# A change to a kernel

A Trainium2 kernel in raw Bass. Each change is traced through the code before it is run; then its result is given, and at the end why.

## The inputs

The reference program's inputs, by name, type and shape:

~~~text
L0_attn_x: float32 [2, 512, 256]
L0_attn_Wq: float32 [256, 256]
L0_attn_bq: float32 [256]
L0_attn_Wk: float32 [256, 256]
L0_attn_bk: float32 [256]
L0_attn_Wv: float32 [256, 256]
L0_attn_bv: float32 [256]
L0_ffn_gate_w: float32 [64, 256]
L0_ffn_w_gate_up: float32 [64, 352, 256]
L0_ffn_w_down: float32 [64, 256, 176]
L0_ffn_ws_gate_up: float32 [704, 256]
L0_ffn_ws_down: float32 [256, 352]
~~~

## The kernel

This version passes the check below. Parts that the changes do not touch are left out, as marked.

~~~python
from contextlib import ExitStack
import concourse.bass as bass
from concourse import mybir
P = 128
T, H = 1024, 256
NC = T // P
E, TOPK, F = 64, 6, 176
FS = 352
HEADS, D = 8, 32
HG = P // D
NG = H // P
SEQ_CHUNKS = 4
ROW = H + E
EXTRA = 1
TILES = E + EXTRA
RING = 16
# ... lines 17 to 22 left out
KS_SLOT = 2
BIG = 3.0e38
UNCHOSEN = 4096.0
SKIP = 4096
# ... lines 27 to 37 stand in the diff
WARM_UP = 14
PACE = 3
LOOP_PACE = 2
C16 = {}
_at = 0
for _n, _w in (("tri", P), ("ones", P), ("place", 240), ("tok", NC * E), ("tokc", NC)):
    C16[_n] = (_at, _at + _w)
    _at += _w
C16W = _at
def build(nc, x, wq, wkv, bq, bkv, gate, sgu, sdn, w1, w2, c32, c16, out):
    f32, f16, i32 = mybir.dt.float32, mybir.dt.float16, mybir.dt.int32
# ... lines 49 to 54 left out
    with ExitStack() as ctx:
        def sb(name, shape, dt=f32):
            return ctx.enter_context(nc.sbuf_tensor(name, shape, dt))
        def sem(name):
            return ctx.enter_context(nc.semaphore(name))
        k32 = sb("k32", [P, C32W])
        k16 = sb("k16", [P, C16W], f16)
        def c_32(n):
            return k32[:, C32[n][0]:C32[n][1]]
        def c_16(n):
            return k16[:, C16[n][0]:C16[n][1]]
        ident = c_32("ident")
        def slab(name, words):
            return sb(name, [P, words])
        def view(s, at, *dims, dt=f32):
            n = 1
            for d in dims:
                n *= d
            v = s[:, at:at + n * mybir.dt.size(dt) // 4]
            if dt != f32:
                v = v.bitcast(dt)
            names = "abcd"[:len(dims)]
            return v.rearrange(f"p ({' '.join(names)}) -> p {' '.join(names)}", **dict(zip(names, dims)))
        tab_slab = slab("tab_slab", NC * ROW)
        tab = view(tab_slab, 0, NC, ROW)
        x_again = view(tab_slab, 0, NC, H)
        x_slab = slab("x_slab", NC * H)
        x_sb = view(x_slab, 0, NC, H)
        qT = view(x_slab, 0, NG, T)
# ... lines 84 to 88 left out
        early_w = slab("early_w", 3 * NG * H)
        wq_sb = view(early_w, 0, NG, H)
        wkv_sb = view(early_w, NG * H, NG, 2 * H)
        bq_sb = sb("bq_sb", [P, NG])
        bkv_sb = sb("bkv_sb", [P, 2 * H])
        sdn_sb = sb("sdn_sb", [P, 3, H])
        LG = NC * (E + 2)
        NE = NC * E
        route = slab("route", 2 * LG + 2 * NE)
        lg = view(route, 0, NC, E + 2)
        lgm = view(route, LG, NC, E + 2)
        ex = view(route, 2 * LG, NC, E)
        exm = view(route, 2 * LG + NE, NC, E)
        rank_i = sb("rank_i", [P, NE], i32)
        digits = slab("digits", AHEAD * ROW)
        lo_i = view(digits, 0, NE, dt=i32)
        hi_i = view(digits, NE, NE, dt=i32)
        lo_h = view(digits, 2 * NE, NE, dt=f16)
        hi_h = view(digits, 2 * NE + NE // 2, NE, dt=f16)
# ... lines 108 to 115 stand in the diff
        sm = sb("sm", [P, 4, NC])
        chosen = sb("chosen", [P, NC, E], f16)
        zero = sb("zero", [P, H])
        silu_try = sb("silu_try", [P, 1])
# ... lines 120 to 140 left out
        with nc.sbuf_tensor("w1_ring", [P, RING * W1C], f32) as ring:
            w1_sb = view(ring, 0, RING, W1C)
# ... lines 143 to 145 left out
        qsT = sb("qsT", [P, NG, T])
        kT = sb("kT", [P, NG, T])
        sact_hi, sact_lo = sb("sact_hi", [P, 3, T]), sb("sact_lo", [P, 3, T])
        sdn_hi = sb("sdn_hi", [P, 3, H])
        pT = sb("pT", [P, 4, HG * P])
        end_of_ring = slab("end_of_ring", RING * W1C - 2 * NG * T - 6 * T - 3 * H - 4 * HG * P)
        with nc.sbuf_tensor("first_w2_slots", [P, FIRST_LOADS * H], f32), \
                nc.sbuf_tensor("wkv_lo", [P, NG, 2 * H], f32) as wkv_lo:
            pass
        w2_slab = slab("w2_slab", RING * H)
# ... lines 156 to 161 stand in the diff
        xT, xT_lo = xT_both[:, 0:2, :], xT_both[:, 2:4, :]
        wkv_hi = xT_both.rearrange("p (k a) h -> p k (a h)", k=NG)
        sdn_lo = xT_both[:, 0:3, :]
        sg = sb("sg", [P, 2, F])
        act_slab = slab("act_slab", 8 * P)
        act = view(act_slab, 0, 2, 2 * P)
        aT = view(act_slab, 4 * P, 2, 2 * P)
        half_sum = view(act_slab, 0, TOPK // 2, H)
        total = view(act_slab, TOPK // 2 * H, H)
# ... lines 171 to 174 left out
        kv = sb("kv", [P, NC, 2 * H])
        with nc.sbuf_tensor("one_hots", [P, 24 * NE // 2], f32) as hots:
            lo_hot = view(hots, 0, NC * 8, 16, 8, dt=f16)
            hi_hot = view(hots, 16 * NE // 2, 8, NC, E, dt=f16)
        w_split = slab("w_split", 6 * 4 * F)
        w_hi = view(w_split, 0, 4, 4 * F)
        w_lo = view(w_split, 4 * 4 * F, 2, 4 * F)
# ... lines 182 to 188 stand in the diff
        ident_in = sem("ident_in")
        c16_in = sem("c16_in")
        c32_in = sem("c32_in")
        gate_in = sem("gate_in")
        wq_in = sem("wq_in")
        wkv_in = sem("wkv_in")
        bias_in = sem("bias_in")
# ... lines 196 to 214 left out
        kv_ps, kv_sb = sem("kv_ps"), sem("kv_sb")
# ... lines 216 to 221 left out
        y_ps, y_sb = sem("y_ps"), sem("y_sb")
# ... lines 223 to 230 left out
        late_in = sem("late_in")
        x_again_in = sem("x_again_in")
        sgu_ps, stmp_sb = sem("sgu_ps"), sem("stmp_sb")
        kvb_ready, qs_ready, ks_ready = sem("kvb_ready"), sem("qs_ready"), sem("ks_ready")
        prod_sb, shi_sb, slo_sb = sem("prod_sb"), sem("shi_sb"), sem("slo_sb")
        sdn_hi_ready, sdn_lo_ready = sem("sdn_hi_ready"), sem("sdn_lo_ready")
        kT_ps, kT_a, kT_v = sem("kT_ps"), sem("kT_a"), sem("kT_v")
# ... lines 238 to 243 stand in the diff
        out_v = out.rearrange("(c p) h -> p c h", p=P)
        resid_v = resid[0:T, :].rearrange("(c p) h -> p c h", p=P)
        table_v = table.rearrange("(c p) h -> p c h", p=P)
        def rr(ap):
            return ap.bitcast(mybir.dt.float32r)
# ... lines 249 to 261 left out
        def _(sp):
            for n in range(4):
                sp.dma_start(x_sb[:, 2 * n:2 * n + 2, :], x_v[:, 2 * n:2 * n + 2, :]).then_inc(x_in[n], 16)
            sp.dma_start(k32[:, 0:P], c32[:, 0:P]).then_inc(ident_in, 16)
            sp.dma_start(gate_sb[:], gate).then_inc(gate_in, 16)
            sp.dma_start(wq_sb[:], wq).then_inc(wq_in, 16)
            sp.dma_start(bq_sb[:], bq).then_inc(bias_in, 16)
            sp.dma_start(bkv_sb[:], bkv.partition_broadcast(P)).then_inc(bias_in, 16)
            sp.dma_start(k16[:], c16).then_inc(c16_in, 16)
            sp.dma_start(wkv_sb[:], wkv).then_inc(wkv_in, 16)
            sp.dma_start(k32[:, P:C32_LATE], c32[:, P:C32_LATE]).then_inc(c32_in, 16)
# ... lines 273 to 296 left out
                    sp.dma_start(w2_sb[:, s, :], w2[bass.ds(e, 1), :, :].rearrange("a p c -> p (a c)"))\
                        .then_inc(w_in[s], 16)
            late = [(sdn_sb[:, 0:2, :], sdn[0:2 * P, :].rearrange("(c p) h -> p c h", p=P), shared_in),
                    (sdn_sb[0:FS - 2 * P, 2, :], sdn[2 * P:FS, :], shared_in)]
# ... lines 301 to 306 stand in the diff
                if n < EXTRA:
                    sp.wait_ge(ov_expert_ready, n + 1)
                    e = sp.value_load(ov_e[0:1, n:n + 1], min_val=0, max_val=E - 1)
                    sp.dma_start(w1_sb[:, n, :], w1[bass.ds(e, 1), :, :].rearrange("a p c -> p (a c)"))\
# ... lines 311 to 313 left out
                elif n - EXTRA < len(late):
                    dst, src, done = late[n - EXTRA]
                    sp.dma_start(dst, src).then_inc(done, 16)
            sp.wait_ge(ov_ready, 1)
            n_ov = sp.value_load(ov_n[0:1, 0:1], min_val=0, max_val=E - 1)
            with sp.If(n_ov > 0):
                with sp.Fori(0, n_ov) as j:
                    sp.wait_ge(y_ps, j + TILES)
# ... lines 322 to 329 left out
            sp.wait_ge(resid_done, n_ov * 16 + 32)
            sp.sem_inc(sp_waited, 1)
            for n in range(2):
# ... lines 333 to 339 stand in the diff
        def _(pool):
            nc.gpsimd.memset(zero[:], 0.0).then_inc(zero_ready, 1)
            nc.gpsimd.memset(silu_try[:], 0.0).then_inc(silu_zero, 1)
# ... lines 343 to 345 left out
            G = nc.gpsimd
            for k in range(NG):
                pool.wait_ge(xhi_ready, k + 1)
                G.tensor_tensor(rr(xn_lo[k][:]), xnT[:, k, :], xn_hi[:, k, :], ALU.subtract).then_inc(xlo_ready, 1)
            pool.wait_ge(wkv_hi_ready, 1)
            G.tensor_tensor(rr(wkv_lo[:]), wkv_sb[:], wkv_hi, ALU.subtract).then_inc(wkv_lo_ready, 1)
            pool.wait_ge(chosen_ready, 1)
            pool.wait_ge(ex_ready, NC)
            G.tensor_tensor(exm[:], ex[:], chosen[:], ALU.mult).then_inc(exm_ready, 1)
# ... lines 355 to 361 left out
            G.tensor_tensor(tab[:, :, H:ROW], exm[:], bc(sm[:, 3, :], [P, NC, E]), ALU.mult).then_inc(comb_ready, 1)
# ... lines 363 to 387 left out
                pool.sem_inc(pool_waited, 1)
                gather(k % AHEAD)
            fetch(0, 0)
# ... lines 391 to 408 stand in the diff
                with pool.Fori(0, n_ov) as j:
                    pool.wait_ge(ov_idx_ready, j + 1)
                    pool.sem_inc(pool_waited, 1)
# ... lines 412 to 417 left out
                    pool.sem_inc(pool_waited, 1)
                    pool.indirect_dma_start(
                        out=resid, out_offset=bass.IndirectOffsetOnAxis(ap=ov_idx[:, 1:2], axis=0),
# ... lines 421 to 432 stand in the diff
                pool.wait_ge(y_out[b], y_stores(b))
            for c in range(NC):
                gather_parts(c)
        @block.scalar
        def _(act_e):
            act_e.wait_ge(var_ready, 1)
            nc.scalar.activation(rs[:, 1, :], rs[:, 0, :], ACT.Sqrt).then_inc(std_ready, 1)
            for n in range(2):
                act_e.wait_ge(xnT_ps, n + 1)
                nc.scalar.copy(xnT[:, 0, n * 512:(n + 1) * 512], ps[n][:]).then_inc(xnT_a, 1)
            for k, ready in enumerate((xnT_a, xnT_v)):
                act_e.wait_ge(ready, 2)
                nc.scalar.copy(rr(xn_hi[:, k, :]), xnT[:, k, :]).then_inc(xhi_ready, 1)
            act_e.wait_ge(wkv_in, 16)
            nc.scalar.copy(rr(wkv_hi), wkv_sb[:]).then_inc(wkv_hi_ready, 1)
            act_e.wait_ge(shifted_ready, 1)
# ... lines 449 to 451 left out
            act_e.wait_ge(bias_in, 32)
            for n in range(4):
                if n == 2:
                    act_e.wait_ge(exm_ready, 1)
                    for c in range(NC):
                        nc.scalar.activation(lgm[:, c, 0:E], exm[:, c, :], ACT.Identity,
                                             accum_out=sm[:, 1, c:c + 1]).then_inc(sums_ready, 1)
                act_e.wait_ge(q_ps, n + 1)
                nc.scalar.activation(qT[:, n // 2, (n % 2) * 512:(n % 2 + 1) * 512], ps[n % 2][:], ACT.Identity,
                                     bias=bq_sb[:, n // 2:n // 2 + 1]).then_inc(q_sb, 1)
            act_e.wait_ge(silu_zero, 1)
            nc.scalar.activation(silu_try[:], silu_try[:], ACT.Silu)
            def split_w(i, k):
                t = i * RING + k
                act_e.wait_ge(w_in[k % RING], i * 32 + 32 * (k // RING + 1))
                if not (isinstance(t, int) and t < 4):
                    act_e.wait_ge(gu_ps, t - 3)
                nc.scalar.copy(rr(w_hi[:, k % 4, :]), w1_sb[:, k % RING, 0:4 * F]).then_inc(whi_sb, 1)
            def evac_xT(t, k):
                act_e.wait_ge(xT_ps, t + 1)
                if not (isinstance(t, int) and t < 2):
                    act_e.wait_ge(gu_ps, t - 1)
                nc.scalar.copy(rr(xT[:, k % 2, :]), ps[k % 2][:, 0:H]).then_inc(xT_sb, 1)
            def silu(t, k):
                act_e.wait_ge(gu_ps, t + 1)
                if not (isinstance(t, int) and t < 2):
                    act_e.wait_ge(act_sb, t - 1)
                nc.scalar.activation(sg[:, k % 2, :], ps[2 + k % 2][:, 0:F], ACT.Silu).then_inc(sg_sb, 1)
            def evac_aT(t, k):
                act_e.wait_ge(aT_ps, t + 1)
                if not (isinstance(t, int) and t < 2):
                    act_e.wait_ge(y_ps, t - 1)
                nc.scalar.copy(aT[:, k % 2, :], ps[4 + k % 2][:, 0:2 * P]).then_inc(aT_sb, 1)
            def evac_y(t, k, first):
                act_e.wait_ge(y_ps, t + 1)
                if not first:
                    act_e.wait_ge(y_out[k % Y_BUFS], (t - k) * (16 // Y_BUFS) + 16 * (k // Y_BUFS))
                nc.scalar.copy(y[:, k % Y_BUFS, :], ps[6 + k % 2][:, 0:H]).then_inc(y_sb, 1)
            for c in range(NC):
                act_e.wait_ge(kv_ps, c + 1)
                nc.scalar.copy(kv[:, c, :], ps[c % 4][:]).then_inc(kv_sb, 1)
                if c == NC - 3:
                    act_e.wait_ge(diag_ps, 1)
# ... lines 495 to 513 left out
            with act_e.Fori(0, E // RING - 1) as i:
# ... lines 515 to 520 left out
            act_e.wait_ge(ov_ready, 1)
            n_ov = act_e.value_load(ov_n[0:1, 0:1], min_val=0, max_val=E - 1)
            with act_e.If(n_ov > 0):
                with act_e.Fori(0, n_ov) as j:
                    act_e.wait_ge(ov_w_in, j * 32 + 32)
                    nc.scalar.copy(rr(w_hi[:, 0, :]), w1_sb[:, 0, 0:4 * F]).then_inc(whi_sb, 1)
                    act_e.wait_ge(xT_ps, j + (TILES + 1))
                    nc.scalar.copy(rr(xT[:, 0, :]), ps[0][:, 0:H]).then_inc(xT_sb, 1)
                    act_e.wait_ge(gu_ps, j + (TILES + 1))
                    nc.scalar.activation(sg[:, 0, :], ps[2][:, 0:F], ACT.Silu).then_inc(sg_sb, 1)
                    act_e.wait_ge(aT_ps, j + (TILES + 1))
                    nc.scalar.copy(aT[:, 0, :], ps[4][:, 0:2 * P]).then_inc(aT_sb, 1)
                    act_e.wait_ge(y_ps, j + (TILES + 1))
                    act_e.wait_ge(y_out[0], y_stores(0))
                    act_e.wait_ge(resid_done, j * 16 + 32)
                    nc.scalar.copy(y[:, 0, :], ps[6][:, 0:H]).then_inc(y_sb, 1)
            act_e.wait_ge(y_ps, n_ov + TILES)
            act_e.wait_ge(shared_in, 64)
            last = FS - 2 * P
            nc.scalar.copy(rr(sdn_hi[:, 0:2, :]), sdn_sb[:, 0:2, :]).then_inc(sdn_hi_ready, 1)
            nc.scalar.copy(rr(sdn_hi[0:last, 2, :]), sdn_sb[0:last, 2, :]).then_inc(sdn_hi_ready, 1)
            def high_product(n):
                rows_n = P if n % 3 < 2 else last
                act_e.wait_ge(prod_sb, n + 1)
                nc.scalar.copy(rr(sact_hi[0:rows_n, n % 3, (n // 3) * 512:(n // 3 + 1) * 512]),
                               sprod[0:rows_n, n % 2, :]).then_inc(shi_sb, 1)
            for n in range(6):
                act_e.wait_ge(sgu_ps, n + 1)
                if n >= 2:
                    act_e.wait_ge(prod_sb, n - 1)
                rows_n = P if n % 3 < 2 else last
                nc.scalar.activation(stmp[0:rows_n, n % 2, :], ps[(n % 2) * 2][0:rows_n, :], ACT.Silu)\
                    .then_inc(stmp_sb, 1)
                if n >= 1:
                    high_product(n - 1)
                if n in (3, 4):
                    half = n - 3
# ... lines 558 to 563 stand in the diff
            def link(ins):
                step[0] += 1
                ins.then_inc(dve_step, 1)
                dve.wait_ge(dve_step, step[0])
# ... lines 568 to 572 left out
            link(ins)
            for c in range(NC):
                ins = V.bn_aggr(mv[:, c, :], stats[:, c, :])
            link(ins)
            V.tensor_scalar(rs[:, 0, :], mv[:, :, 1], 1e-5, None, ALU.add).then_inc(var_ready, 1)
            dve.wait_ge(std_ready, 1)
            link(V.reciprocal(rs[:, 2, :], rs[:, 1, :]))
            link(V.tensor_tensor(rs[:, 3, :], rs[:, 2, :], rs[:, 2, :], ALU.mult))
            link(V.scalar_tensor_tensor(rs[:, 3, :], rs[:, 3, :], -0.5, rs[:, 0, :], ALU.mult, ALU.mult))
            link(V.scalar_tensor_tensor(rs[:, 2, :], rs[:, 3, :], 1.5, rs[:, 2, :], ALU.add, ALU.mult))
            for c in range(NC):
                V.tensor_scalar(tab[:, c, 0:H], x_sb[:, c, :], mv[:, c, 0:1], rs[:, 2, c:c + 1],
                                ALU.subtract, ALU.mult).then_inc(xn_ready, 1)
# ... lines 586 to 593 left out
            link(V.tensor_copy(lg[:, :, 0:E], ps[4][:].rearrange("p (c e) -> p c e", e=E)))
            for c in range(NC):
                ins = V.max(top8[:, c, :], lg[:, c, 0:E])
            link(ins)
            link(V.tensor_scalar(neg_max[:], top8[:, :, 0], -1.0, None, ALU.mult))
# ... lines 599 to 602 left out
            link(ins)
# ... lines 604 to 606 left out
            link(V.scalar_tensor_tensor(rank_i[:], chosen[:].rearrange("p c e -> p (c e)"), -UNCHOSEN, ps[5][:],
                                        ALU.mult, ALU.add))
            V.tensor_scalar(lo_i[:], rank_i[:], 15, None, ALU.bitwise_and)
            link(V.tensor_scalar(hi_i[:], rank_i[:], 4, None, ALU.arith_shift_right))
# ... lines 611 to 614 left out
            for b in range(8):
                V.scalar_tensor_tensor(hi_hot[:, b, :, :].rearrange("p c e -> p (c e)"), hi_h[:],
                                       float(b) - UNCHOSEN / 16, c_16("tok"), ALU.is_equal, ALU.mult)
            dve.wait_ge(sums_ready, NC)
            link(V.reciprocal(sm[:, 2, :], sm[:, 0, :]))
            link(V.tensor_tensor(sm[:, 1, :], sm[:, 1, :], sm[:, 2, :], ALU.mult))
            link(V.tensor_scalar(sm[:, 1, :], sm[:, 1, :], 1e-20, None, ALU.add))
            link(V.reciprocal(sm[:, 3, :], sm[:, 1, :]))
            V.tensor_tensor(sm[:, 3, :], sm[:, 3, :], sm[:, 2, :], ALU.mult).then_inc(share_ready, 1)
# ... lines 624 to 629 left out
            V.tensor_tensor(diag[:].rearrange("p g b e -> p (g b) e"), ps[7][:].rearrange("p (gb e) -> p gb e", e=8),
                            c_32("mask8").unsqueeze(1).to_broadcast([P, 64, 8]), ALU.mult).then_inc(diag_ready, 1)
# ... lines 632 to 643 left out
            V.tensor_scalar(ov_n[:], ov[0:1, 1, E - 1:E], float(-EXTRA), 0.0, ALU.add, ALU.max).then_inc(ov_ready, 1)
            V.tensor_tensor(ov[:, 2, :], ov[:, 1, :], ov[:, 0, :], ALU.subtract).then_inc(counts_read, 1)
            dve.wait_ge(counts_read, 1)
            def gate_up(t, k, comb):
# ... lines 648 to 650 left out
                V.scalar_tensor_tensor(act[:, k % 2, 0:F], ps[2 + k % 2][:, F:2 * F], comb, sg[:, k % 2, :],
                                       ALU.mult, ALU.mult).then_inc(act_sb, 1)
            def w_low(t, k):
# ... lines 654 to 656 left out
                V.tensor_tensor(rr(w_lo[:, k % 2, :]), w1_sb[:, k % RING, 0:4 * F], w_hi[:, k % 4, :],
                                ALU.subtract).then_inc(wlo_sb, 1)
# ... lines 659 to 666 left out
                chained(V.tensor_tensor(ov[:, 3, :], ov_one[:, n, :], c_32("iota_e"), ALU.mult))
# ... lines 668 to 682 left out
            def hot_half(n):
                part, shape = slice(n * (NC // 2), (n + 1) * (NC // 2)), [P, NC // 2, P]
                return V.tensor_tensor(ov_hot[:, part, :], c_32("iota_s").unsqueeze(1).to_broadcast(shape),
                                       bc(ov_adj[:, part], shape), ALU.is_equal)
# ... lines 687 to 698 left out
                chained(V.scalar_tensor_tensor(key_move[:], ov[:, 2, :], float(P), c_32("slot_x"), ALU.mult,
                                               ALU.subtract))
# ... lines 701 to 703 left out
                chained(V.tensor_tensor(key[:], key[:], c_32("slot_e").unsqueeze(1).to_broadcast([P, NC, E]), ALU.add))
# ... lines 705 to 722 left out
            def expert_dve(t, k, first=False, last=False):
                ahead = not (last and k >= RING + EXTRA - 2)
                if ahead:
                    w_low(t + 2, k + 2)
                if last and k >= RING - 1:
                    if k < RING + EXTRA - 1:
                        j = k - (RING - 1)
                        dve.wait_ge(sg_sb, E + j + 1)
                        extra_weight((k + 1) % AHEAD, j, link)
# ... lines 732 to 736 left out
                nxt = fetched_at(k) if last else k
# ... lines 738 to 743 left out
            for k in range(4):
                expert_dve(k, k, first=True)
                if k in pieces_at:
                    piece, n = pieces_at[k]
                    piece(n, link)
# ... lines 749 to 751 left out
            for k in range(4, RING + EXTRA):
# ... lines 753 to 755 left out
                expert_dve(E - RING + k, k, last=True)
                if k in pieces_at:
                    piece, n = pieces_at[k]
                    piece(n, link)
            n_ov = dve.value_load(ov_n[0:1, 0:1], min_val=0, max_val=E - 1)
            def ov_body(j):
# ... lines 762 to 770 left out
                V.tensor_scalar(ov_t[:, 0:1], lst, 0.0, float(SKIP + 1), ALU.is_equal, ALU.mult)
                olink(V.tensor_scalar(ov_t[:, 1:2], lst, 0.0, c_32("padrow"), ALU.is_equal, ALU.mult))
                dve.wait_ge(resid_done, j * 16 + 32)
                V.scalar_tensor_tensor(ov_idx[:, 0:1], lst, -1.0, ov_t[:, 0:1], ALU.add, ALU.add)
                V.scalar_tensor_tensor(ov_idx[:, 1:2], lst, -1.0, ov_t[:, 1:2], ALU.add, ALU.add)\
# ... lines 776 to 781 left out
                V.scalar_tensor_tensor(act[:, 0, 0:F], ps[2][:, F:2 * F], ov_s[:, 4:5], sg[:, 0, :],
                                       ALU.mult, ALU.mult).then_inc(act_sb, 1)
                assert count[0] == OV_LINKS, count
            OV_LINKS = 14
# ... lines 786 to 792 stand in the diff
                cols = slice((n // 3) * 512, (n // 3 + 1) * 512)
                dve.wait_ge(shi_sb, n + 1)
                V.tensor_tensor(rr(sact_lo[0:rows_n, n % 3, cols]), sprod[0:rows_n, n % 2, :],
                                sact_hi[0:rows_n, n % 3, cols], ALU.subtract).then_inc(slo_sb, 1)
            def scale_q(g):
                V.tensor_tensor(qsT[:, g, :].rearrange("p (c i) -> p c i", i=P),
                                qT[:, g, :].rearrange("p (c i) -> p c i", i=P),
                                c_32("qscale")[:, g * P:(g + 1) * P].unsqueeze(1).to_broadcast([P, NC, P]),
                                ALU.mult).then_inc(qs_ready, 1)
            def sum_parts(c):
                slot = c % SUM_CHUNKS
                dve.wait_ge(parts_in[slot], 16 * TOPK * (c // SUM_CHUNKS + 1))
                if c >= 1:
                    dve.wait_ge(total_ready, c)
                V.tensor_tensor(half_sum[:], part_sb[slot][:, 0:TOPK // 2, :], part_sb[slot][:, TOPK // 2:TOPK, :],
                                ALU.add).then_inc(parts_read, 1)
                dve.wait_ge(parts_read, c + 1)
                link(V.tensor_tensor(half_sum[:, 0, :], half_sum[:, 0, :], half_sum[:, 1, :], ALU.add))
                V.tensor_tensor(total[:], half_sum[:, 0, :], half_sum[:, 2, :], ALU.add).then_inc(total_ready, 1)
                if c == 0:
                    dve.wait_ge(x_again_in, 32)
# ... lines 814 to 841 stand in the diff
                if n == 0:
                    dve.wait_ge(resid_done, n_ov * 16 + 32)
                    for b in range(Y_BUFS):
                        dve.wait_ge(y_out[b], y_stores(b))
                if n >= 2:
# ... lines 847 to 894 stand in the diff
            mm = nc.tensor.matmul
            pe.wait_ge(zero_ready, 1)
            for _ in range(WARM_UP):
                mm(ps[7][:, 0:H], zero[:, 0:P], zero[:], start=True, stop=True)
            pe.wait_ge(ident_in, 16)
            for c in range(NC):
                pe.wait_ge(xn_ready, c + 1)
                for k in range(NG):
                    ins = nc.tensor.transpose(ps[2 * k + c // 4][:, (c % 4) * P:(c % 4 + 1) * P],
                                              tab[:, c, k * P:(k + 1) * P], ident)
# ... lines 905 to 907 left out
            for c in range(NC):
                pe.wait_ge(xnT_a, c // 4 + 1)
                pe.wait_ge(xnT_v, c // 4 + 1)
                for k in range(NG):
                    ins = mm(ps[4][:, c * E:(c + 1) * E], xnT[:, k, c * P:(c + 1) * P], gate_sb[:, k, :],
# ... lines 913 to 915 left out
            def q_unit(m):
# ... lines 917 to 919 left out
                for k in range(NG):
                    ins = mm(ps[m % 2][:], wq_sb[:, k, g * P:(g + 1) * P], xnT[:, k, n * 512:(n + 1) * 512],
# ... lines 922 to 927 left out
            mm(ps[5][:], c_16("tri"), chosen[:].rearrange("p c e -> p (c e)"), start=True, stop=False)
            for c in range(NC - 1):
                ins = mm(ps[5][:, (c + 1) * E:].rearrange("p (c e) -> p c e", e=E), c_16("ones"),
                   chosen[:, c:c + 1, :].to_broadcast([P, NC - 1 - c, E]), start=False, stop=(c == NC - 2))
            ins.then_inc(rank_ps, 1)
            for c in range(NC):
                ins = mm(ps[6][:, 0:E], c_16("ones"), chosen[:, c, :], start=(c == 0), stop=(c == NC - 1))
# ... lines 935 to 940 left out
            def kv_chunk(c):
                if c >= 4:
                    pe.wait_ge(kv_sb, c - 3)
                part = slice(c * P, (c + 1) * P)
                for k in range(NG):
                    passes = ((xn_hi[:, k, part], wkv_hi), (xn_lo[k][:, part], wkv_hi), (xn_hi[:, k, part], wkv_lo))
                    for n, (a, b) in enumerate(passes):
                        ins = mm(ps[c % 4][:], rr(a), rr(b[:, k, :]), start=(k == 0 and n == 0),
# ... lines 949 to 953 left out
            for g in range(8):
                for c in range(NC):
                    ins = mm(ps[7][:, g * 64:(g + 1) * 64], lo_hot[:, c * 8 + g, :, :].rearrange("p a e -> p (a e)"),
# ... lines 957 to 960 left out
            for b in range(8):
                lo = C16["place"][0] + 112 - 16 * b
                ins = mm(ps[4][:, 0:E], k16[:, lo:lo + P], diag[:, :, b, :], start=(b == 0), stop=(b == 7))
# ... lines 964 to 1000 left out
            def down(t, k, slot, listed=None):
# ... lines 1002 to 1007 left out
                mm(ps[6 + k % 2][:, 0:H], aT[:, k % 2, 0:P], w1_sb[:, slot, 4 * F:W1C], start=True, stop=False)
                mm(ps[6 + k % 2][:, 0:H], aT[0:F2, k % 2, P:2 * P], w2_sb[0:F2, slot, :],
                   start=False, stop=True).then_inc(y_ps, 1)
            pe.wait_ge(kv_sb, NC)
# ... lines 1012 to 1048 left out
            for m in range(6):
                n, f = m // 3, m % 3
                fw = P if f < 2 else FS - 2 * P
                if m in (3, 4):
                    if m == 3:
                        pe.wait_ge(kvb_ready, NC)
                        pe.wait_ge(y_sb, n_ov + TILES)
                    half = m - 3
                    for c in range(4 * half, 4 * half + 4):
                        for g in range(NG):
                            ins = nc.tensor.transpose(ps[4 + 2 * g + half][:, (c % 4) * P:(c % 4 + 1) * P],
                                                      kv[:, c, g * P:(g + 1) * P], ident)
                    ins.then_inc(kT_ps, 1)
                if m >= 2:
                    pe.wait_ge(prod_sb, m - 1)
                else:
                    pe.wait_ge(y_sb, TILES)
                for o in range(2):
                    for k in range(NG):
                        ins = mm(ps[(m % 2) * 2 + o][0:fw, :], sgu_sb[:, k, o * FS + f * P:o * FS + f * P + fw],
                                 xnT[:, k, n * 512:(n + 1) * 512], start=(k == 0), stop=(k == NG - 1))
                ins.then_inc(sgu_ps, 1)
            def scores(c):
                if c >= 1:
                    pe.wait_ge(p_sb, 2 * c)
                for g in range(NG):
                    at = g * P
                    for h in range(HG):
                        rows_h = slice(h * D, (h + 1) * D)
# ... lines 1078 to 1118 stand in the diff
                        at = g * P + h * D
# ... lines 1120 to 1125 stand in the diff
    betas = np.linspace(np.log2(1.0 / 32.0), np.log2(1.0 / 512.0), HEADS).astype(np.float32)
    g = (np.float32(1.0) - np.exp2(betas).astype(np.float32)).astype(np.float64)
    a = {}
    a["ident"] = np.eye(P)
    a["mask8"] = (p[:, None] % 8 == np.arange(8)[None, :])
    a["padrow"] = (T + 1 + p)[:, None]
    a["iota_e"] = np.tile(np.arange(E), (P, 1))
    a["slot_e"] = np.tile(np.arange(E) * P + UNCHOSEN + 1, (P, 1))
# ... lines 1134 to 1146 stand in the diff
    b["place"] = (np.arange(240)[None, :] - 112 == p[:, None] // 8)
    tok = np.arange(NC)[None, :] * P + p[:, None] + 1
    b["tok"] = np.repeat(tok, E, axis=1)
    b["tokc"] = tok
    c16 = np.concatenate([np.asarray(b[n], np.float16) for n in C16], 1)
    return c32, c16
def kernel(**inputs):
    import numpy as np
    import concourse.bacc as bacc
    from concourse.bass_utils import run_bass_kernel_spmd
    v = {n.replace("L0_attn_", "").replace("L0_ffn_", ""): np.asarray(a) for n, a in inputs.items()}
    def halves(w):
        return np.ascontiguousarray(w.reshape(NG, P, -1).transpose(1, 0, 2))
    c32, c16 = _constants()
    gu = v["w_gate_up"].transpose(0, 2, 1).reshape(E, NG, P, 2 * F).transpose(0, 2, 1, 3).reshape(E, P, NG * 2 * F)
    dn = v["w_down"].transpose(0, 2, 1)
    arrays = {
        "x": v["x"].reshape(T, H),
        "wq": halves(v["Wq"]),
        "wkv": halves(np.concatenate([v["Wk"], v["Wv"]], 1)),
        "bq": np.ascontiguousarray(v["bq"].reshape(NG, P).T),
        "bkv": np.concatenate([v["bk"], v["bv"]]),
        "gate": halves(v["gate_w"].T),
        "sgu": halves(v["ws_gate_up"].T),
        "sdn": np.ascontiguousarray(v["ws_down"].T),
        "w1": np.ascontiguousarray(np.concatenate([gu, dn[:, 0:F1, :]], 2)),
        "w2": np.ascontiguousarray(dn[:, F1:F, :]),
        "c32": c32,
# ... lines 1175 to 1179 left out
    out = nc.dram_tensor("out", (T, H), mybir.dt.float32, kind="ExternalOutput").ap()
    build(nc, *args, out)
    r = run_bass_kernel_spmd(nc, [{f"in_{n}": a for n, a in arrays.items()}], core_ids=[0])
    return r.results[0]["out"].reshape(2, T // 2, H)
~~~

## The check

Each version is built for the chip and then run in the instruction-level simulator with its race detector on. The run must end, and the outputs must be finite and agree with the reference within bounds. A version can fail by a data race, a semaphore race, a deadlock, NaN or inf, wrong values, a read of memory that it has not written, or a refusal by the build. The simulator fills memory that was never written with NaN and refuses most reads of bytes that still belong to an earlier tile. The race detector takes semaphore waits and drains, with what follows from them, as order. Queue order serves between TensorE's matmuls and transposes, except in the row-tile case below; on another engine it does not order a compute instruction's write after an earlier compute instruction's read, whatever the distance. It also counts as data races, when nothing orders them, two engines on one PSUM bank and 32-partition quadrant, reads included; two matmuls from different row tiles of one tiling mode into one bank and quadrant; and two Pool instructions in which different Q7 cores both read or both write the same 16 partitions, the cores being counted from each operand's start partition. A wait on an engine's compute instruction covers its earlier compute instructions. Most reads of SBUF or PSUM bytes last written under another tensor's name are refused, padding included.

## Change 1, to the kernel above

~~~diff
--- before.py
+++ after.py
@@ -27,11 +27,11 @@
 SUM_CHUNKS = 5
 C32 = {}
 _at = 0
-for _n, _w in (("ident", P), ("mask8", 8), ("padrow", 1), ("iota_e", E), ("slot_e", E), ("slot_x", E), ("iota_s", P), ("gc", NG), ("bdmask", P), ("kscale", H), ("qscale", NG * P), ("decay", HEADS * P)):
+for _n, _w in (("ident", P), ("mask8", 8), ("padrow", 1), ("iota_e", E), ("slot_e", E), ("slot_x", E), ("iota_s", P), ("grow", 2 * NG), ("qscale", NG * P), ("decay", HEADS * P)):
     C32[_n] = (_at, _at + _w)
     _at += _w
 C32W = _at
-C32_LATE = C32["gc"][0]
+C32_LATE = C32["grow"][0]
 LATE = 4
 AHEAD = 8
 FIRST_LOADS = 12
@@ -108,8 +108,7 @@
         ov_sel = view(route, NE, NC, E)
         key = view(route, 0, NC, E)
         ov_hot = view(route, 2 * NE, NC, P, dt=f16)
-        state = view(route, 0, 2, NG, P)
-        st_t = view(route, 3 * NE, P)
+        state = view(route, 0, SEQ_CHUNKS - 1, NG, P)
         rank_f = sb("rank_f", [P, NE])
         top8 = sb("top8", [P, NC, 8])
         neg_max = sb("neg_max", [P, NC])
@@ -156,6 +155,8 @@
         w2_sb = view(w2_slab, 0, RING, H)[0:F2]
         ks = view(w2_slab, KS_SLOT * H, NC, H)
         stmp = view(w2_slab, (KS_SLOT + NC) * H, 2, 512)
+        o_slots = (0, 1, KS_SLOT + NC + 4, KS_SLOT + NC + 5, *range(KS_SLOT + NC, KS_SLOT + NC + 4))
+        o_parts = [w2_slab[:, n * H:(n + 1) * H] for n in o_slots]
         gcol = sb("gcol", [P, AHEAD], i32)
         rows = view(digits, 0, AHEAD, ROW)
         xT_both = sb("xT_both", [P, 4, H])
@@ -182,7 +183,7 @@
         part_sb = [view(early_w, 0, TOPK, H), view(w_split, 0, TOPK, H), view(w_split, TOPK * H, TOPK, H),
                    view(end_of_ring, 0, TOPK, H), view(digits, 0, TOPK, H)]
         sgu_sb = sb("sgu_sb", [P, NG, 2 * FS])
-        res = sb("res", [P, 2, H])
+        kscale = sb("kscale", [P, (SEQ_CHUNKS - 1) * H])
         banks = ctx.enter_context(nc.psum_tensor("ps", [P, 8, 512], f32))
         ps = [banks[:, b, :] for b in range(8)]
         x_in = [sem(f"x_in{n}") for n in range(4)]
@@ -238,6 +239,7 @@
         s_ps, p_sb = sem("s_ps"), sem("p_sb")
         o_ps, st_ps, st_sb = sem("o_ps"), sem("st_ps"), sem("st_sb")
         total_ready, x_sum, res_sb, last_in = sem("total_ready"), sem("x_sum"), sem("res_sb"), sem("last_in")
+        o_sb, state_zero = sem("o_sb"), sem("state_zero")
         out_done = [sem("out_done0"), sem("out_done1")]
         sp_waited, pool_waited = sem("sp_waited"), sem("pool_waited")
         x_v = x.rearrange("(c p) h -> p c h", p=P)
@@ -301,6 +303,7 @@
             late += [(sgu_sb[:, n, :], sgu[:, n, :], shared_in) for n in range(NG)]
             half = (C32_LATE + C32W) // 2
             late += [(k32[:, lo:hi], c32[:, lo:hi], late_in) for lo, hi in ((C32_LATE, half), (half, C32W))]
+            late.append((kscale[:], c32[:, C32W:], late_in))
             for n in range(RING + EXTRA):
                 t = E - RING + n
                 store_tile(t, t, routed[t * P:(t + 1) * P, :])
@@ -333,7 +336,7 @@
                 sp.dma_start(x_again[:, 4 * n:4 * n + 4, :], resid_v[:, 4 * n:4 * n + 4, :]).then_inc(x_again_in, 16)
             for c in range(NC):
                 sp.wait_ge(res_sb, c + 1)
-                sp.dma_start(out_v[:, c, :], res[:, c % 2, :]).then_inc(out_done[c % 2], 16)
+                sp.dma_start(out_v[:, c, :], x_again[:, c, :]).then_inc(out_done[c % 2], 16)
             for k in range(2):
                 sp.wait_ge(out_done[k], 16 * (NC // 2))
         @block.gpsimd
@@ -391,18 +394,27 @@
             with pool.Fori(0, E // RING - 1) as i:
                 for k in range(1, RING + 1):
                     fetch(i * RING + k, k)
+            def bias_kv(c):
+                G.tensor_tensor(kv[:, c, :], kv[:, c, :], bkv_sb[:], ALU.add).then_inc(kvb_ready, 1)
+            def scale_k(c):
+                m = c % SEQ_CHUNKS
+                pool.wait_ge(y_ps, E - RING + KS_SLOT + c + 1)
+                G.tensor_tensor(ks[:, c, :], kv[:, c, 0:H], kscale[:, m * H:(m + 1) * H], ALU.mult)\
+                    .then_inc(ks_ready, 1)
             for k in range(1, RING + EXTRA + 1):
                 if fetched_at(k) is not None:
                     fetch(E - RING + fetched_at(k), fetched_at(k))
-            pool.wait_ge(kv_sb, NC)
-            pool.wait_ge(bias_in, 32)
-            for c in range(NC):
-                G.tensor_tensor(kv[:, c, :], kv[:, c, :], bkv_sb[:], ALU.add).then_inc(kvb_ready, 1)
-            pool.wait_ge(late_in, 32)
-            pool.wait_ge(kvb_ready, NC)
-            for c in range(NC):
-                pool.wait_ge(y_ps, E - RING + KS_SLOT + c + 1)
-                G.tensor_tensor(ks[:, c, :], kv[:, c, 0:H], c_32("kscale"), ALU.mult).then_inc(ks_ready, 1)
+                if k == 2:
+                    pool.wait_ge(kv_sb, NC)
+                    pool.wait_ge(bias_in, 32)
+                if 2 <= k < 2 + NC:
+                    bias_kv(k - 2)
+                if k == 2 + NC:
+                    pool.wait_ge(late_in, 32)
+                    pool.wait_ge(kvb_ready, NC)
+                    for c in range(NC):
+                        if c % SEQ_CHUNKS < SEQ_CHUNKS - 1:
+                            scale_k(c)
             pool.wait_ge(ov_ready, 1)
             n_ov = pool.value_load(ov_n[0:1, 0:1], min_val=0, max_val=E - 1)
             with pool.If(n_ov > 0):
@@ -421,12 +433,6 @@
                         in_=y[:, 0, :], in_offset=None, compute_op=ALU.add).then_inc(resid_done, 16)
             pool.wait_ge(y_ps, n_ov + TILES)
             pool.sem_inc(pool_waited, 1)
-            pool.wait_ge(sdn_hi_ready, 2)
-            G.tensor_tensor(rr(sdn_lo[:, 0:2, :]), sdn_sb[:, 0:2, :], sdn_hi[:, 0:2, :], ALU.subtract)\
-                .then_inc(sdn_lo_ready, 1)
-            last = FS - 2 * P
-            G.tensor_tensor(rr(sdn_lo[0:last, 2, :]), sdn_sb[0:last, 2, :], sdn_hi[0:last, 2, :], ALU.subtract)\
-                .then_inc(sdn_lo_ready, 1)
             pool.wait_ge(keys_ready, 1)
             pool.wait_ge(zero_row_out, 16)
             for b in range(Y_BUFS):
@@ -558,6 +564,32 @@
                     act_e.wait_ge(kT_ps, half + 1)
                     nc.scalar.copy(kT[:, 0, half * 512:(half + 1) * 512], ps[4 + half][:]).then_inc(kT_a, 1)
             high_product(5)
+            def evac_state(c, g):
+                m = c % SEQ_CHUNKS
+                act_e.wait_ge(st_ps, NG * (c - c // SEQ_CHUNKS) + g + 1)
+                if c >= SEQ_CHUNKS:
+                    act_e.wait_ge(o_ps, 2 * (m + 2))
+                for h in range(HG):
+                    rows_h, cols_h = slice(h * D, (h + 1) * D), slice(h * D, (h + 1) * D)
+                    if m == 0:
+                        ins = nc.scalar.copy(state[rows_h, m, g, cols_h], ps[6 + g][rows_h, cols_h])
+                    else:
+                        at = (m - 1) * NG + g
+                        ins = nc.scalar.activation(state[rows_h, m, g, cols_h], ps[6 + g][rows_h, cols_h],
+                                                   ACT.Identity, scale=c_32("grow")[rows_h, at:at + 1])
+                ins.then_inc(st_sb, 1)
+            def evac_o(c):
+                act_e.wait_ge(o_ps, 2 * (c + 1))
+                nc.scalar.copy(o_parts[c], ps[4 + c % 2][:, 0:H]).then_inc(o_sb, 1)
+            act_e.wait_ge(state_zero, 1)
+            act_e.wait_ge(prod_sb, 6)
+            for g in range(NG):
+                evac_state(0, g)
+            for c in range(NC):
+                if c + 1 < NC and (c + 1) % SEQ_CHUNKS < SEQ_CHUNKS - 1:
+                    for g in range(NG):
+                        evac_state(c + 1, g)
+                evac_o(c)
         @block.vector
         def _(dve):
             step = [0]
@@ -786,7 +818,7 @@
             with dve.If(n_ov > 0):
                 with dve.Fori(0, n_ov) as j:
                     ov_body(j)
-            dve.wait_ge(late_in, 32)
+            dve.wait_ge(late_in, 48)
             last = FS - 2 * P
             def low_product(n):
                 rows_n = P if n % 3 < 2 else last
@@ -814,28 +846,42 @@
                 dve.wait_ge(total_ready, c + 1)
                 V.tensor_tensor(x_again[:, c, :], total[:], x_again[:, c, :], ALU.add).then_inc(x_sum, 1)
             def finish(c):
-                dve.wait_ge(o_ps, 2 * (c + 1))
+                dve.wait_ge(o_sb, c + 1)
                 dve.wait_ge(x_sum, c + 1)
-                if c >= 2:
-                    dve.wait_ge(out_done[c % 2], 16 * (c // 2))
-                V.tensor_tensor(res[:, c % 2, :], ps[4 + c % 2][:, 0:H], x_again[:, c, :], ALU.add).then_inc(res_sb, 1)
+                V.tensor_tensor(x_again[:, c, :], o_parts[c], x_again[:, c, :], ALU.add).then_inc(res_sb, 1)
             def sum_last():
                 c, part = NC - 1, part_sb[(NC - 1) % SUM_CHUNKS]
-                dve.wait_ge(o_ps, 2 * NC)
-                V.tensor_tensor(x_again[:, c, :], ps[4 + c % 2][:, 0:H], x_again[:, c, :], ALU.add).then_inc(x_sum, 1)
                 dve.wait_ge(parts_in[c % SUM_CHUNKS], 16 * (TOPK + TOPK - 1))
                 dve.wait_ge(total_ready, c)
                 link(V.tensor_tensor(half_sum[:, 0:2, :], part[:, 0:2, :], part[:, 2:4, :], ALU.add))
                 link(V.tensor_tensor(half_sum[:, 0, :], half_sum[:, 0, :], half_sum[:, 1, :], ALU.add))
                 link(V.tensor_tensor(total[:], half_sum[:, 0, :], part[:, 4, :], ALU.add))
-                dve.wait_ge(x_sum, c + 1)
                 link(V.tensor_tensor(x_again[:, c, :], total[:], x_again[:, c, :], ALU.add))
+                dve.wait_ge(o_sb, NC)
+                link(V.tensor_tensor(x_again[:, c, :], o_parts[c], x_again[:, c, :], ALU.add))
                 dve.wait_ge(last_in, 16)
-                dve.wait_ge(out_done[c % 2], 16 * (c // 2))
-                V.tensor_tensor(res[:, c % 2, :], x_again[:, c, :], part[:, 5, :], ALU.add).then_inc(res_sb, 1)
+                V.tensor_tensor(x_again[:, c, :], x_again[:, c, :], part[:, 5, :], ALU.add).then_inc(res_sb, 1)
+            LAST_SUMS = [[(sum_parts, 1)], [(finish, 0), (sum_parts, 2)], [(finish, 1)], [(finish, 2), (sum_parts, 3)],
+                         [(finish, 3), (sum_parts, 4)], [(finish, 4)], [(sum_parts, 5), (finish, 5)],
+                         [(sum_parts, 6), (finish, 6)]]
+            def decayed(c):
+                dve.wait_ge(s_ps, c + 1)
+                for g in range(NG):
+                    u = 2 * c + g
+                    if u >= 4:
+                        dve.wait_ge(o_ps, u - 3)
+                    V.tensor_tensor(pT[:, u % 4, :].rearrange("p (h i) -> p h i", i=P),
+                                    banks[:, 0:HG, g * P:(g + 1) * P],
+                                    c_32("decay")[:, g * HG * P:(g + 1) * HG * P].rearrange("p (h i) -> p h i", i=P),
+                                    ALU.mult).then_inc(p_sb, 1)
             dve.wait_ge(q_sb, 4)
             dve.wait_ge(y_ps, n_ov + TILES)
-            scale_q(0)
+            V.memset(state[:], 0.0).then_inc(state_zero, 1)
+            dve.wait_ge(sdn_hi_ready, 2)
+            V.tensor_tensor(rr(sdn_lo[:, 0:2, :]), sdn_sb[:, 0:2, :], sdn_hi[:, 0:2, :], ALU.subtract)\
+                .then_inc(sdn_lo_ready, 1)
+            V.tensor_tensor(rr(sdn_lo[0:last, 2, :]), sdn_sb[0:last, 2, :], sdn_hi[0:last, 2, :], ALU.subtract)\
+                .then_inc(sdn_lo_ready, 1)
             for n in range(6):
                 rows_n = P if n % 3 < 2 else last
                 dve.wait_ge(stmp_sb, n + 1)
@@ -847,48 +893,23 @@
                     dve.wait_ge(slo_sb, n - 1)
                 V.tensor_tensor(sprod[0:rows_n, n % 2, :], ps[(n % 2) * 2 + 1][0:rows_n, :], stmp[0:rows_n, n % 2, :],
                                 ALU.mult).then_inc(prod_sb, 1)
-                if n == 0:
-                    scale_q(1)
-                else:
+                if n < 2:
+                    scale_q(n)
+                if n >= 1:
                     low_product(n - 1)
                 if n in (3, 4):
                     half = n - 3
                     dve.wait_ge(kT_ps, half + 1)
                     V.tensor_copy(kT[:, 1, half * 512:(half + 1) * 512], ps[6 + half][:]).then_inc(kT_v, 1)
-                if n == 3:
+                if n == 4:
                     sum_parts(0)
             low_product(5)
-            sum_parts(1)
-            n_state = 0
-            for c in range(NC):
-                dve.wait_ge(s_ps, c + 1)
-                for g in range(NG):
-                    u = 2 * c + g
-                    if u >= 4:
-                        dve.wait_ge(o_ps, u - 3)
-                    V.tensor_tensor(pT[:, u % 4, :].rearrange("p (h i) -> p h i", i=P),
-                                    banks[:, 0:HG, g * P:(g + 1) * P],
-                                    c_32("decay")[:, g * HG * P:(g + 1) * HG * P].rearrange("p (h i) -> p h i", i=P),
-                                    ALU.mult).then_inc(p_sb, 1)
-                if c >= 1:
-                    if c >= NC - 2:
-                        sum_parts(c - 1)
-                    finish(c - 1)
-                m = c % SEQ_CHUNKS
-                if m < SEQ_CHUNKS - 1:
-                    for g in range(NG):
-                        n_state += 1
-                        dve.wait_ge(st_ps, n_state)
-                        if m == 0:
-                            V.tensor_tensor(state[:, 0, g, :], ps[6 + n_state % 2][:, 0:P], c_32("bdmask"), ALU.mult)\
-                                .then_inc(st_sb, 1)
-                        else:
-                            dve.wait_ge(st_sb, n_state - 1)
-                            link(V.tensor_tensor(st_t[:], ps[6 + n_state % 2][:, 0:P], c_32("bdmask"), ALU.mult))
-                            V.scalar_tensor_tensor(state[:, m % 2, g, :], state[:, (m - 1) % 2, g, :],
-                                                   c_32("gc")[:, g:g + 1], st_t[:], ALU.mult, ALU.add).then_inc(st_sb, 1)
-                if c in (1, 2, 4):
-                    sum_parts({1: 2, 2: 3, 4: 4}[c])
+            decayed(0)
+            for c in range(NC):
+                if c + 1 < NC:
+                    decayed(c + 1)
+                for what, n in LAST_SUMS[c]:
+                    what(n)
             sum_last()
         @block.tensor
         def _(pe):
@@ -1078,41 +1099,34 @@
                         ins = mm(ps[h][:, at:at + P], kT[rows_h, g, c * P:(c + 1) * P],
                                  qT[rows_h, g, c * P:(c + 1) * P], start=True, stop=True)
                 ins.then_inc(s_ps, 1)
-            pe.wait_ge(kT_a, 2)
-            pe.wait_ge(kT_v, 2)
-            pe.wait_ge(qs_ready, NG)
-            pe.wait_ge(ks_ready, NC)
-            pe.wait_ge(prod_sb, 6)
-            scores(0)
-            n_state = 0
-            for c in range(NC):
-                m = c % SEQ_CHUNKS
-                bank = ps[4 + c % 2]
-                if c == 0:
-                    pe.wait_ge(sdn_lo_ready, 2)
+            def shared_down(c):
+                if c >= 2:
+                    pe.wait_ge(o_sb, c - 1)
                 if c % 4 == 0:
                     pe.wait_ge(slo_sb, 3 if c < 4 else 6)
-                if c >= 2:
-                    pe.wait_ge(res_sb, c - 1)
                 for f in range(3):
                     fw = P if f < 2 else FS - 2 * P
                     for n, (a, b) in enumerate(((sact_hi, sdn_hi), (sact_lo, sdn_hi), (sact_hi, sdn_lo))):
-                        mm(bank[:, 0:H], rr(a[0:fw, f, c * P:(c + 1) * P]), rr(b[0:fw, f, :]),
+                        mm(ps[4 + c % 2][:, 0:H], rr(a[0:fw, f, c * P:(c + 1) * P]), rr(b[0:fw, f, :]),
                            start=(f == 0 and n == 0), stop=False)
-                if c + 1 < NC:
-                    scores(c + 1)
-                if m < SEQ_CHUNKS - 1:
-                    for g in range(NG):
-                        n_state += 1
-                        if n_state >= 3:
-                            pe.wait_ge(st_sb, n_state - 2)
-                        mm(ps[6 + n_state % 2][:, 0:P], ks[:, c, g * P:(g + 1) * P],
-                           kv[:, c, H + g * P:H + (g + 1) * P], start=True, stop=True).then_inc(st_ps, 1)
+            def states(c):
+                m = c % SEQ_CHUNKS
+                if m >= SEQ_CHUNKS - 1:
+                    return
+                done = NG * (c - c // SEQ_CHUNKS)
+                for g in range(NG):
+                    if c >= 1:
+                        pe.wait_ge(st_sb, done - NG + g + 1)
+                    mm(ps[6 + g][:, 0:P], ks[:, c, g * P:(g + 1) * P], kv[:, c, H + g * P:H + (g + 1) * P],
+                       start=(m == 0), stop=True).then_inc(st_ps, 1)
+            def outputs(c):
+                m = c % SEQ_CHUNKS
+                bank = ps[4 + c % 2]
                 for g in range(NG):
                     u = 2 * c + g
                     if m > 0:
-                        pe.wait_ge(st_sb, (c // SEQ_CHUNKS) * 2 * (SEQ_CHUNKS - 1) + 2 * (m - 1) + g + 1)
-                        mm(bank[:, g * P:(g + 1) * P], qsT[:, g, c * P:(c + 1) * P], state[:, (m - 1) % 2, g, :],
+                        pe.wait_ge(st_sb, NG * (c - 1 - c // SEQ_CHUNKS) + g + 1)
+                        mm(bank[:, g * P:(g + 1) * P], qsT[:, g, c * P:(c + 1) * P], state[:, m - 1, g, :],
                            start=False, stop=False)
                     pe.wait_ge(p_sb, u + 1)
                     for h in range(HG):
@@ -1120,6 +1134,23 @@
                         ins = mm(bank[:, at:at + D], pT[:, u % 4, h * P:(h + 1) * P], kv[:, c, H + at:H + at + D],
                                  start=False, stop=(h == HG - 1 and g == 1))
                     ins.then_inc(o_ps, 1)
+            pe.wait_ge(kT_a, 2)
+            pe.wait_ge(kT_v, 2)
+            pe.wait_ge(sdn_lo_ready, 2)
+            pe.wait_ge(qs_ready, NG)
+            pe.wait_ge(ks_ready, NC - NC // SEQ_CHUNKS)
+            shared_down(0)
+            states(0)
+            pe.wait_ge(prod_sb, 6)
+            scores(0)
+            shared_down(1)
+            for c in range(NC):
+                if c + 1 < NC:
+                    scores(c + 1)
+                    states(c + 1)
+                    if c >= 1:
+                        shared_down(c + 1)
+                outputs(c)
 def _constants():
     import numpy as np
     p = np.arange(P)
@@ -1134,13 +1165,13 @@
     a["slot_x"] = np.tile((np.arange(E) - (E - 1)) * P, (P, 1))
     a["iota_s"] = np.tile(np.arange(P), (P, 1))
     head = np.arange(NG)[None, :] * HG + p[:, None] // D
-    a["gc"] = g[head] ** P
-    a["bdmask"] = (p[:, None] // D == p[None, :] // D)
-    a["kscale"] = g[np.arange(H)[None, :] // D] ** (P - 1 - p)[:, None]
+    a["grow"] = (g[head][:, None, :] ** (P * np.arange(1, SEQ_CHUNKS - 1))[None, :, None]).reshape(P, 2 * NG)
+    a["kscale"] = np.concatenate([g[np.arange(H)[None, :] // D] ** (P - 1 - p - m * P)[:, None]
+                                  for m in range(SEQ_CHUNKS - 1)], 1)
     a["qscale"] = (g[head][:, :, None] ** (p + 1)[None, None, :]).reshape(P, NG * P)
     diff = p[None, None, :] - p[:, None, None]
     a["decay"] = np.where(diff >= 0, g[None, :, None] ** np.maximum(diff, 0), 0.0).reshape(P, HEADS * P)
-    c32 = np.concatenate([np.asarray(a[n], np.float32) for n in C32], 1)
+    c32 = np.concatenate([np.asarray(a[n], np.float32) for n in (*C32, 'kscale')], 1)
     b = {}
     b["tri"] = (p[:, None] < p[None, :])
     b["ones"] = np.ones((P, P))
~~~

### Trace

1. Hunks in order.
- Constants: `gc`, `bdmask` and `kscale` leave `C32`; `grow` (4 columns) enters and `C32_LATE` starts there.
- `state` becomes three slots at word 0 of `route`; `st_t` goes.
- `o_parts` is laid over `w2_slab`.
- `res` is replaced by `kscale`, 768 words.
- Semaphores `o_sb` and `state_zero` are added.
- SP: a third DMA on `late_in`, filling `kscale`; the output is stored from `x_again`.
- Pool: bias and key scaling move into the fetch loop; `sdn_lo` leaves.
- ACT: `evac_state` and `evac_o` are added.
- DVE: waits `late_in` 48, clears `state`, makes `sdn_lo`, and has a new order of sums.
- PE: split into `shared_down`, `states` and `outputs`, with states accumulated in banks 6 and 7.
- Host: `grow` and `kscale` are built.

2. Constants and space. `k32` loses 2+128+256 and gains 4 words, so 382 fewer. `kscale` exceeds `res` by 256. The total shrinks by 126 words per partition. `c32[:, C32W:]` covers the appended `kscale`, 3*256 = 768 columns, equal to the tile. `grow` index `(m-1)*NG+g` matches the reshape (power, g).

3. Algebra. Chunk m' is scaled by g^(127-p-128m'). The sum through m, times g^(128m), gives g^(127-p+128(m-m')), the proper decay. For m=0 it is copied unscaled. The largest factor is about (31/32)^-256, near 3400, which is finite. The mask is replaced by copying only the diagonal 32x32 blocks into a zeroed `state`. The values hold.

4. Is the accumulation in banks 6 and 7 intact? `start=(m == 0)` clears and sets the bits for columns 0:128; m=1,2 add. Scores use banks 0 to 3 and `shared_down` uses 4 and 5, so no other start touches the bank. The Trainium skill (PSUM page) allows a synchronised read in mid-group. `states(1)` waits `st_sb` 1 and 2; `states(4)` has done=6 and waits 5 and 6; `states(6)` has done=10 and waits 9 and 10. Each PE write follows ACT's read of that bank. Before c=0, `kT_v` 2 covers DVE's reads of banks 6 and 7.

5. `state` reuse. `evac_state(4,g)` waits `o_ps` 4, after `outputs(1)`, the reader of slot 0. For c=6, m=2, it waits 8, after `outputs(3)`. `outputs(5)` waits `st_sb` 7 and 8, `outputs(7)` waits 11 and 12; these are the matching chunks. ACT writes after `state_zero`, and PE gets the zeros through `st_sb`. The memset covers `route` words 0:768 and follows `y_ps` at `n_ov + TILES`, which comes behind `act_sb` of DVE's tiles. Some pieces that use `route` are in omitted lines, so nothing is claimed of them.

6. `o_parts`. `stmp` is slots 10 to 13 and `ks` is 2 to 9. Outputs 0 to 3 take 0, 1, 14, 15; outputs 4 to 7 take 10 to 13. ACT has waited `y_ps` for all tiles, so weight reads are over, and `prod_sb` 6 ends DVE's reads of `stmp`. All go by the name `w2_slab`. `ks` chunks 3 and 7 are never written, and `states` returns for both.

7. Can the three queues block each other? PE c=0: `scores(1)` needs `p_sb` 2 from `decayed(0)`; `states(1)` needs `evac_state(0)`, enabled by the earlier `states(0)`. c=1: `shared_down(2)` needs `o_sb` 1, which needs `o_ps` 2 from `outputs(0)`. c=3: `evac_state(4)` waits `st_ps` 7, issued before `outputs(3)`. Last: `evac_o(7)` needs `o_ps` 16. `decayed(2)` needs `o_ps` 1 and 2, already issued. No cycle appears.

8. Final sums. `finish(c)` waits `o_sb` c+1 and `x_sum` c+1, then writes `x_again` in place; SP reads only after `res_sb` c+1. `sum_last` links each step. `sdn_lo` on DVE waits `sdn_hi_ready` 2 and PE waits `sdn_lo_ready` 2. These close.

9. Who writes `kscale` before its first read? SP does, by `late.append((kscale[:], c32[:, C32W:], late_in))`. The list has 2 + 2 + 2 + 1 = 7 entries, issued at n=1..7. The two `k32` pieces go at n=5 and n=6, `kscale` at n=7, after `store_tile` of tile 55. `late_in` therefore ends at 48. DVE waits 48. Pool has `pool.wait_ge(late_in, 32)` at k=10 and then `G.tensor_tensor(ks[:, c, :], kv[:, c, 0:H], kscale[:, m * H:(m + 1) * H], ALU.mult)`.

10. Does anything else order that read after the load? `scale_k(0)` waits `y_ps` 51 and `scale_k(6)` waits 57. Those are PE completions and carry nothing about SP's load completing. `kvb_ready` and `kv_sb` do not either. Omitted lines in `fetch` deal with gathers, and the printed lines give this load only `late_in` as its signal. At 32 the two `k32` pieces alone may have counted, with the `kscale` DMA in flight or not yet issued. The Trainium skill (DMA page) says that completion is known only from the full count, and that DMAs sharing a semaphore can fill each other's count. So Pool's read and the DMA write of `kscale` are unordered on every schedule.

11. Labels. The wait at 32 out of 48 can also be met by mixed increments, which makes it a semaphore race too. If the read comes early, unwritten `kscale` is NaN. The common fact is the unordered pair on `kscale`, met as Pool reads beside the pending SP write.

12. Forecast: the PE, ACT and DVE rearrangement holds on the printed lines, but Pool's threshold on `late_in` stayed at 32 while its new operand comes with the third load. A data race on `kscale` is expected first, with a semaphore-race report as the nearest alternative.

Verdict before the run: it fails with a data race (chance of passing: 4 in 100).

### Result

The version read memory that it had not written, or went out of bounds.

~~~text
RuntimeError: Attempt to read data for sbuf tensor kscale (id: 74) accessed memory that's potentially conflicting with
  - one_hots (line 177, 
~~~

## Trying a fix

Step 9 found it: the refused `kscale` read is Pool's, let through by `pool.wait_ge(late_in, 32)` before the third load landed. The bytes still bore the name `one_hots`, whose words 5632 to 6143 lie under `kscale`, behind `w_split` (4224) and `sgu_sb` (1408). The message is cut after line 177.

~~~diff
--- before.py
+++ after.py
@@ -411,5 +411,5 @@
                     bias_kv(k - 2)
                 if k == 2 + NC:
-                    pool.wait_ge(late_in, 32)
+                    pool.wait_ge(late_in, 48)
                     pool.wait_ge(kvb_ready, NC)
                     for c in range(NC):
~~~

Three loads of 16 make 48, so Pool reads `kscale` only after all of it has landed. SP issues the third after storing tile 55, while Pool's own `scale_k(6)` already waits for `y_ps` 57, so the higher count should bring no new deadlock. No space changes. DVE already waits for 48, and ACT reads `grow` behind `state_zero`. A later fault in the reordered attention, which this early stop hid, is the main risk. Chance of passing: 80 in 100.

The patched version stopped with an error in the simulator.

~~~text
RuntimeError: I-4123: start=False matmul into ps outside an open accumulation group in that PSUM bank (none started, already stopped, or the data belongs to another group): missing start=True?
~~~

### A second try, on top of the first

The first try's fault is gone: the `kscale` refusal no longer appears, and a second fault that it hid now shows. The simulator refuses a matmul with `start=False` into `ps` outside an open group. In `states`, `start=(m == 0), stop=True` opens and closes the group at m=0. The matmuls of m=1 and m=2 into `ps[6 + g]` then come with `start=False` after that stop. Step 4 followed the written-bits but not the stops. This patch gives every snapshot a well-formed group. Moving the stop to m=2 would also form one, but ACT would then read banks 6 and 7 inside an open group, which the skill page allows the hardware and no run here has shown the simulator to accept. Summing chunks c-m to c afresh closes each group before its read; `ks` and `kv` still hold those chunks.

~~~diff
--- before.py
+++ after.py
@@ -1118,6 +1118,8 @@
                     if c >= 1:
                         pe.wait_ge(st_sb, done - NG + g + 1)
-                    mm(ps[6 + g][:, 0:P], ks[:, c, g * P:(g + 1) * P], kv[:, c, H + g * P:H + (g + 1) * P],
-                       start=(m == 0), stop=True).then_inc(st_ps, 1)
+                    for j in range(c - m, c + 1):
+                        ins = mm(ps[6 + g][:, 0:P], ks[:, j, g * P:(g + 1) * P], kv[:, j, H + g * P:H + (g + 1) * P],
+                                 start=(j == c - m), stop=(j == c))
+                    ins.then_inc(st_ps, 1)
             def outputs(c):
                 m = c % SEQ_CHUNKS
~~~

Each group now starts at chunk c-m and stops at c, giving the same sum in the same order. The wait on `st_sb` still stands before the first write, and `st_ps` still rises once per g, so both counts hold at 12. It costs 6 extra matmuls per sequence and no space. `outputs` keeps one open group per bank. What remains is a fault further on, in the in-place sums or the state copies. Chance of passing: 82 in 100.

The patched version passed the check.

The run confirms that closed groups satisfy the simulator, with `late_in` at 48 for Pool; it was not run on a chip. The last patch cures the group fault. It gives up the carried sum: m=1 and m=2 redo earlier chunks, 12 more matmuls over both sequences. The smaller form, `stop` only at m=2, was not tried, so nothing here shows whether ACT's read in an open group would be accepted.

## Why change 1 failed

First fault: the DMA page of the Trainium skill says that only the full count shows that the data landed. Before the change the key scale stood in `C32`, in the two `k32` pieces, and 32 was the full count of those two loads. A chip could scale the keys by old fp16 one-hot patterns read as fp32. That is not run.

Second fault: the simulator takes `start` and `stop` as the ends of an accumulation group, and a state matmul with `start=False`, as written here, must fall inside an open one. Written-bits that are still set do not reopen it. Before the change each state matmul had `start=True, stop=True`, so each was a whole group, and DVE carried the sum in `state`. The change moved that carry into PSUM and left `stop=True` on every chunk.

On a chip the bits decide alone: the PSUM page says that `last_mm` has no observable effect, so by that page the m=1 and m=2 matmuls would add as step 4 traced. That is not run either.

The trace in hindsight. Steps 9 and 10 reached the first cause, and their numbers hold: seven entries, n=7, tile 55, 32 against 48.

The ranking in step 12 is wrong. It put a race first on a wrong answer to what an early read finds. Step 11 says "If the read comes early, unwritten `kscale` is NaN", assuming bytes that nobody had written. Step 2 added only a total and never placed `kscale` over the freed `one_hots`, where its first 512 words lie on written bytes. The check's text says that most reads of bytes last written under another tensor's name are refused. The wait opens once the pieces of n=5 and n=6 have landed, while the third load is queued behind tile 55, so an early read was likely and that refusal the likely first report.

Step 12 also says that the PE rearrangement "holds on the printed lines". It did not in the simulator. Step 4 read `start=(m == 0)` and concluded "m=1,2 add", without weighing `stop=True` on the same line. The patched version waits for 48 in Pool and opens and closes a group for each state.

To carry over. When a load is added to a shared semaphore, raise every wait that guards its data to the new full count, on each engine. A wait that guards only the earlier loads may keep its count only where the new load is ordered after that wait or after the loads it counts; otherwise raise it too, or give the new load its own semaphore. To name the failure, work out whose bytes the new tensor lies on and whether the read is likely to come before the load. When separate matmuls become one running sum, check `stop` as well as `start`: here the simulator refused a `start=False` that followed a `stop=True` in its bank without a new start.
